# First-layer setup buffers moved into the attention buffers, with half of the mask tiles staged in SBUF and stored during attention

A Trainium2 kernel in raw Bass, reviewed for correctness before it was run.

## The reference

~~~python
import numpy as np
import jax
import jax.numpy as jnp
def _softmax(x, axis=-1):
    return jax.nn.softmax(x, axis=axis)
def _gelu(x):
    return jax.nn.gelu(x, approximate=True)
def _silu(x):
    return jax.nn.silu(x)
def _sigmoid(x):
    return jax.nn.sigmoid(x)
def _layernorm(x, axis=-1, eps=1e-05):
    m = jnp.mean(x, axis=axis, keepdims=True)
    v = jnp.var(x, axis=axis, keepdims=True)
    return (x - m) / jnp.sqrt(v + eps)
def _scatter_add(tgt, idx, src, axis=0):
    return tgt.at[idx].add(src)
def _segment_sum(src, seg, n):
    return jax.ops.segment_sum(src, seg, n)
kernel_name = 'mk_adj_preln_d4_adj_r2_a0f541'
def setup_inputs(seed: int=0):
    np.random.seed(seed)
    _w = jnp.asarray
    def _rec_inputs():
        import jax
        import jax.numpy as jnp
        _gk = jax.random.key(seed)
        x = -0.0005207 + 1.001 * jax.random.normal(jax.random.fold_in(_gk, 1), (2048, 256), jnp.float32)
        _a = jax.random.bernoulli(jax.random.fold_in(_gk, 2), 0.00195312, (2048, 2048))
        _a = jnp.logical_or(_a, jnp.swapaxes(_a, -1, -2))
        _a = jnp.logical_or(_a, jnp.eye(2048, dtype=bool))
        _af = _a.astype(jnp.float32)
        adj = _af
        return (x, adj)
    x, adj = _rec_inputs()
    def _L0_gnn_setup():
        import jax, jax.numpy as jnp
        import numpy as np
        N = 2048
        INPUT_DIM = 256
        KEY_DIM = 64
        OUT_DIM = 256
        N_HEADS = 8
        IDENTITY_BIAS = 0.01
        MASK_VAL = 1e+16
        def _xavier(key, shape, gain=np.sqrt(2.0)):
            std = gain * np.sqrt(2.0 / (shape[-2] + shape[-1]))
            return jax.random.normal(key, shape, dtype=jnp.float32) * np.float32(std)
        key = jax.random.key(seed)
        kx, ka, kk, kq, kv, ko = jax.random.split(key, 6)
        node_matrix = jax.random.normal(kx, (N, INPUT_DIM), dtype=jnp.float32)
        adjacency_matrix = jax.random.bernoulli(ka, 0.01, (N, N)).astype(jnp.float32)
        Wks = _xavier(kk, (N_HEADS, INPUT_DIM, KEY_DIM))
        Wqs = _xavier(kq, (N_HEADS, INPUT_DIM, KEY_DIM))
        Wvs = _xavier(kv, (N_HEADS, INPUT_DIM, KEY_DIM))
        Wo = _xavier(ko, (N_HEADS, KEY_DIM, OUT_DIM))
        return {'node_matrix': node_matrix, 'adjacency_matrix': adjacency_matrix, 'Wks': Wks, 'Wqs': Wqs, 'Wvs': Wvs, 'Wo': Wo}
    _L0_gnn_all = _L0_gnn_setup()
    _L0_gnn_in = {k: v for k, v in _L0_gnn_all.items() if k in ('Wks', 'Wqs', 'Wvs', 'Wo')}
    del _L0_gnn_all
    def _L1_gnn_setup():
        import jax, jax.numpy as jnp
        import numpy as np
        N = 4096
        D = 256
        EPS = 1e-12
        key = jax.random.key(seed)
        k1, k2 = jax.random.split(key)
        cur = jax.random.normal(k1, (N, D), dtype=jnp.float32)
        incidence_m = jax.random.normal(k2, (N, N), dtype=jnp.float32)
        return {'cur': cur, 'incidence_m': incidence_m}
    _L1_gnn_all = _L1_gnn_setup()
    _L1_gnn_in = {k: v for k, v in _L1_gnn_all.items() if k in ()}
    del _L1_gnn_all
    def _L2_gnn_setup():
        import jax, jax.numpy as jnp
        import numpy as np
        N = 4096
        D_IN = 256
        D_OUT = 256
        NEG_BIG = -9000000000000000.0
        key = jax.random.key(seed)
        kx, ka, kw, kb, kn, ke = jax.random.split(key, 6)
        x = jax.random.normal(kx, (N, D_IN), dtype=jnp.float32)
        adj = (jax.random.uniform(ka, (N, N)) > 0.9).astype(jnp.float32)
        stdv = 1.0 / np.sqrt(D_OUT)
        weight = jax.random.uniform(kw, (D_IN, D_OUT), minval=-stdv, maxval=stdv, dtype=jnp.float32)
        bias = jax.random.uniform(kb, (D_OUT,), minval=-stdv, maxval=stdv, dtype=jnp.float32)
        node_w = jax.random.uniform(kn, (D_IN, 1), minval=-1.0, maxval=1.0, dtype=jnp.float32)
        stdv_e = 1.0 / np.sqrt(D_IN)
        edge_w = jax.random.uniform(ke, (D_IN, D_IN), minval=-stdv_e, maxval=stdv_e, dtype=jnp.float32)
        return {'x': x, 'adj': adj, 'weight': weight, 'bias': bias, 'node_w': node_w, 'edge_w': edge_w}
    _L2_gnn_all = _L2_gnn_setup()
    _L2_gnn_in = {k: v for k, v in _L2_gnn_all.items() if k in ('weight', 'bias', 'node_w', 'edge_w')}
    del _L2_gnn_all
    def _L3_gnn_setup():
        import jax, jax.numpy as jnp
        import numpy as np
        AVG_DEG = 32
        key = jax.random.key(seed)
        k1, k2, k3 = jax.random.split(key, 3)
        N, D_IN, D_OUT = (4096, 256, 256)
        x = jax.random.normal(k1, (N, D_IN), dtype=jnp.float32)
        u = jax.random.uniform(k2, (N, N), dtype=jnp.float32)
        A = (u < AVG_DEG / (2.0 * N)).astype(jnp.float32)
        A = A + A.T
        A = jnp.clip(A, 0.0, 1.0) * (1.0 - jnp.eye(N, dtype=jnp.float32))
        W = jax.random.normal(k3, (D_OUT, D_IN), dtype=jnp.float32) * (1.0 / np.sqrt(D_IN))
        b = jnp.zeros((D_OUT,), dtype=jnp.float32)
        return {'x': x, 'A': A, 'W': W, 'b': b}
    _L3_gnn_all = _L3_gnn_setup()
    _L3_gnn_in = {k: v for k, v in _L3_gnn_all.items() if k in ('W', 'b')}
    del _L3_gnn_all
    return {'x': x, 'adj': adj, 'L0_gnn_Wks': _L0_gnn_in['Wks'], 'L0_gnn_Wqs': _L0_gnn_in['Wqs'], 'L0_gnn_Wvs': _L0_gnn_in['Wvs'], 'L0_gnn_Wo': _L0_gnn_in['Wo'], 'L2_gnn_weight': _L2_gnn_in['weight'], 'L2_gnn_bias': _L2_gnn_in['bias'], 'L2_gnn_node_w': _L2_gnn_in['node_w'], 'L2_gnn_edge_w': _L2_gnn_in['edge_w'], 'L3_gnn_W': _L3_gnn_in['W'], 'L3_gnn_b': _L3_gnn_in['b']}
def reference(x, adj, L0_gnn_Wks, L0_gnn_Wqs, L0_gnn_Wvs, L0_gnn_Wo, L2_gnn_weight, L2_gnn_bias, L2_gnn_node_w, L2_gnn_edge_w, L3_gnn_W, L3_gnn_b):
    import jax
    import jax.numpy as jnp
    def _L0_gnn_ref(node_matrix, adjacency_matrix, Wks, Wqs, Wvs, Wo):
        import jax, jax.numpy as jnp
        import numpy as np
        N = 2048
        INPUT_DIM = 256
        KEY_DIM = 64
        OUT_DIM = 256
        N_HEADS = 8
        IDENTITY_BIAS = 0.01
        MASK_VAL = 1e+16
        def _xavier(key, shape, gain=np.sqrt(2.0)):
            std = gain * np.sqrt(2.0 / (shape[-2] + shape[-1]))
            return jax.random.normal(key, shape, dtype=jnp.float32) * np.float32(std)
        n = node_matrix.shape[0]
        kd = Wks.shape[-1]
        eye = jnp.eye(n, dtype=node_matrix.dtype)
        adj = jnp.maximum(adjacency_matrix, eye)
        q = jnp.einsum('nd,hdk->hnk', node_matrix, Wqs)
        k = jnp.einsum('nd,hdk->hnk', node_matrix, Wks)
        v = jnp.einsum('nd,hdk->hnk', node_matrix, Wvs)
        scores = jnp.einsum('hqk,hmk->hqm', q, k) * kd ** (-0.5)
        scores = scores + IDENTITY_BIAS * eye - MASK_VAL * (1.0 - adj)
        att = jax.nn.softmax(scores, axis=-1)
        return jnp.einsum('hqm,hmk,hko->qo', att, v, Wo)
    def _L1_gnn_ref(cur, incidence_m):
        import jax, jax.numpy as jnp
        import numpy as np
        N = 4096
        D = 256
        EPS = 1e-12
        mask = incidence_m > 0
        head = jax.lax.stop_gradient(mask.astype(incidence_m.dtype))
        head = head / jnp.maximum(jnp.sqrt(jnp.sum(head * head, axis=-1, keepdims=True)), EPS)
        inc = incidence_m + head
        edge_fea = inc @ cur
        edge_degree = jnp.sum(inc, axis=-1, keepdims=True)
        return edge_fea / edge_degree
    def _L2_gnn_ref(x, adj, weight, bias, node_w, edge_w):
        import jax, jax.numpy as jnp
        import numpy as np
        N = 4096
        D_IN = 256
        D_OUT = 256
        NEG_BIG = -9000000000000000.0
        node_att = jax.nn.softmax(x @ node_w, axis=0)
        h = x @ edge_w
        e = h @ h.T
        e = jnp.where(adj > 0, e, NEG_BIG)
        edge_att = jax.nn.softmax(e, axis=1)
        combined_att = node_att * edge_att
        support = x @ weight
        output = adj * combined_att @ support
        return output + bias
    def _L3_gnn_ref(x, A, W, b):
        import jax, jax.numpy as jnp
        import numpy as np
        AVG_DEG = 32
        N = A.shape[0]
        A_t = A + jnp.eye(N, dtype=A.dtype)
        deg = jnp.sum(A_t, axis=1)
        d_inv_sqrt = jnp.where(deg > 0, jax.lax.rsqrt(deg), 0.0)
        adj_norm = A_t * d_inv_sqrt[:, None] * d_inv_sqrt[None, :]
        h = adj_norm @ x
        out = h @ W.T + b
        return jax.nn.relu(out)
    h = jnp.maximum(_layernorm(x, axis=-1), 0.0)
    x = x + _L0_gnn_ref(h, adj, L0_gnn_Wks, L0_gnn_Wqs, L0_gnn_Wvs, L0_gnn_Wo)
    h = jnp.maximum(_layernorm(x, axis=-1), 0.0)
    x = x + _L1_gnn_ref(h, adj)
    h = jnp.maximum(_layernorm(x, axis=-1), 0.0)
    x = x + _L2_gnn_ref(h, adj, L2_gnn_weight, L2_gnn_bias, L2_gnn_node_w, L2_gnn_edge_w)
    h = jnp.maximum(_layernorm(x, axis=-1), 0.0)
    x = x + _L3_gnn_ref(h, adj, L3_gnn_W, L3_gnn_b)
    return x
_drawn_inputs = setup_inputs
def setup_inputs(seed=0):
    import zlib
    import numpy as np
    out = dict(_drawn_inputs(seed))
    spreads = {'L3_gnn_b': (0.0, 0.393)}
    factors = {'L2_gnn_weight': 8.0, 'L2_gnn_bias': 4.899, 'L2_gnn_node_w': 21.874, 'L2_gnn_edge_w': 8.0}
    for name, (base, spread) in spreads.items():
        noise = np.random.default_rng([zlib.crc32(name.encode()), seed]).standard_normal(out[name].shape)
        drawn = base * np.exp(spread * noise) if base else spread * noise
        out[name] = jnp.asarray(drawn.astype(out[name].dtype))
    for name, factor in factors.items():
        out[name] = (out[name] * factor).astype(out[name].dtype)
    return out
~~~

## The kernel before

This version passed the check below.

Parts that the change does not touch are left out, as marked.

~~~python
from contextlib import ExitStack
import concourse.bass as bass
from concourse import mybir
F32 = mybir.dt.float32
F16 = mybir.dt.float16
BF16 = mybir.dt.bfloat16
F8 = mybir.dt.float8e4
U16 = mybir.dt.uint16
ALU = mybir.AluOpType
ACT = mybir.ActivationFunctionType
AX_X = mybir.AxisListType.X
RMAX = bass.bass_isa.ReduceOp.max
RADD = bass.bass_isa.ReduceOp.add
P = 128
N = 2048
D = 256
NT = N // P
DC = D // P
H = 8
KD = 64
PAIRS = H // 2
NCH = NT // 2
CQ = 2 * P
UPC = 4
UPP = NCH * UPC
HALF = N // 2
AHEAD = 2
HPP = 6 + 2 * UPP
K_HALF, V_HALF = 2, 8
GRP = 4
VECTOR_GROUP = 3
BIG = 2.0 ** 53
IDENTITY_BIAS = 0.01
LN_EPS = 1e-5
NORM_EPS = 1e-12
LOWEST = -3.0e38
ALL, FIRST, LAST = slice(0, NT), slice(0, NT - 2), slice(NT - 2, NT)
def program(nc, x, adj, Wks, Wqs, Wvs, Wo, weight, bias, node_w, edge_w, W3, b3, out):
    mask_dram = nc.dram_tensor("mask_rows", (NT, P, N), BF16).ap()
    def allocators(ctx):
        def sb(name, shape, dt):
            return ctx.enter_context(nc.sbuf_tensor(name, shape, dt))
        def ps(name, shape, dt=F32):
            return ctx.enter_context(nc.psum_tensor(name, shape, dt))
        def sem(name):
            return ctx.enter_context(nc.semaphore(name))
# ... lines 47 to 59 left out
    nbias = sb("nbias", [P, NT], F32)
    def stand_alone(eng):
        eng.nop(nofuse=True)
    def chained(eng, sem):
# ... lines 64 to 69 left out
    def inverse_root(dve, link, tiles, result, squared_ready, root_ready, n):
# ... lines 71 to 74 left out
        link(nc.vector.tensor_tensor(t, y, y, ALU.mult))
        link(nc.vector.tensor_tensor(t, t, v, ALU.mult))
        link(nc.vector.tensor_scalar(t, t, -0.5, 1.5, ALU.mult, ALU.add))
        link(nc.vector.tensor_tensor(y, y, t, ALU.mult))
    def take_stats(t):
        return nc.vector.bn_stats(stats[:, bass.ds(t, 1), :].rearrange("p t s -> p (t s)"),
                                  acc[:, bass.ds(t, 1), :].rearrange("p t d -> p (t d)"))
    def norm_factors(dve, link, tiles, squared_ready, root_ready, n, scale=None):
        for t in range(tiles.start, tiles.stop):
            last = nc.vector.bn_aggr(meanvar[:, t, :], stats[:, t, :])
        link(last)
        link(nc.vector.tensor_scalar(squared[:, tiles], meanvar[:, tiles, 1], LN_EPS, None, ALU.add))
        inverse_root(dve, link, tiles, rstd, squared_ready, root_ready, n)
        if scale is not None:
            link(nc.vector.tensor_tensor(rstd[:, tiles], rstd[:, tiles], scale[:, tiles], ALU.mult))
        link(nc.vector.scalar_tensor_tensor(out=nbias[:, tiles], in0=meanvar[:, tiles, 0], scalar=-1.0,
                                            in1=rstd[:, tiles], op0=ALU.mult, op1=ALU.mult))
    def take_root(act, tiles, squared_ready, root_ready, n):
        act.wait_ge(squared_ready, n)
# ... lines 94 to 107 left out
            for dc in range(DC):
                for k in range(2):
                    last = nc.tensor.transpose(ps_rows[:, g % 2, dc, k * P:(k + 1) * P],
                                               h[:, 2 * g + k, dc * P:(dc + 1) * P], ident[:])
            last.then_inc(turned, 1)
    def store_turned(dve, hT, ps_rows, turned, evacuated):
        for g in range(NT // 2):
            dve.wait_ge(turned, g + 1)
            nc.vector.tensor_copy(hT[:, :, g * 2 * P:(g + 1) * 2 * P], ps_rows[:, g % 2])\
                .then_inc(evacuated, 1)
    layer0 = ExitStack()
    sb0, ps0, sem0 = allocators(layer0)
    hT = sb0("hT", [P, DC, N], F32)
    w_pair = sb0("w_pair", [P, 3, DC, 2 * KD], F32)
    q_parts = sb0("q_parts", [P, 2, N], F16)
    k_parts = sb0("k_parts", [P, 2, 2, N], F16)
    mask = sb0("mask", [P, 2, N], BF16)
    not_eye = sb0("not_eye", [P, P], BF16)
    ps_s = ps0("ps_s", [P, 2, HALF])
    w_in = sem0("w_in")
    half_full = sem0("half_full")
    half_free = sem0("half_free")
    hi_ready = sem0("hi_ready")
    k_doubled = [sem0(f"k_doubled{half}") for half in range(2)]
    mask_out = [sem0(f"mask_out{k}") for k in range(2)]
    def load_pair(pool, pair):
        for n, w in enumerate((Wqs, Wks, Wvs)):
            for a in range(2):
                pool.dma_start(w_pair[:, n, :, a * KD:(a + 1) * KD],
                               w[bass.ds(2 * pair + a, 1)].rearrange("h (c p) k -> p (h c) k", p=P))\
                    .then_inc(w_in, 16)
    def free_half(pe, pair, n):
        pe.wait_ge(half_free, HPP * pair + n + 1)
    def project(pe, pair, n, half):
        if half == 0 and n == 0:
            pe.wait_ge(w_in, 6 * 16 * (pair + 1))
        free_half(pe, pair, 2 * n + half)
        for c in range(2):
            for dc in range(DC):
                first = half * HALF + c * 512
                last = nc.tensor.matmul(ps_s[:, half, c * 512:(c + 1) * 512], w_pair[:, n, dc, :],
                                        hT[:, dc, first:first + 512], start=(dc == 0), stop=(dc == DC - 1))
        last.then_inc(half_full, 1)
    def hi_parts(act, pair, n, half):
# ... lines 152 to 157 left out
    def lo_parts(dve, pair, n, half):
        dve.wait_ge(hi_ready, 4 * pair + 2 * n + half + 1)
        cols = slice(half * HALF, (half + 1) * HALF)
        for a in range(2):
            if n == 0:
                hi, lo = q_parts[0:KD, a, cols], q_parts[KD:P, a, cols]
            else:
                hi, lo = k_parts[0:KD, a, 0, cols], k_parts[0:KD, a, 1, cols]
            last = nc.vector.scalar_tensor_tensor(out=lo, in0=ps_s[a * KD:(a + 1) * KD, half, :],
                                                  scalar=(KD ** -0.5, 1.0)[n], in1=hi,
                                                  op0=ALU.mult, op1=ALU.subtract)
        last.then_inc(half_free, 1)
    def double_k(sp, pair):
        for half in range(2):
            sp.wait_ge(half_free, HPP * pair + K_HALF + half + 3)
            cols = slice(half * HALF, (half + 1) * HALF)
            sp.dma_start(k_parts[KD:P, :, :, cols], k_parts[0:KD, :, :, cols]).then_inc(k_doubled[half], 16)
    with ExitStack() as ctx:
        sb, ps, sem = allocators(ctx)
        h = sb("h_in", [P, NT, D], F32)
        ident16 = sb("ident16", [P, P], F16)
        adj_in = sb("adj_in", [P, 4, N], F32)
        adj16 = sb("adj16", [P, 2, N], F16)
        ps_adjt = ps("ps_adjt", [P, 2, N], F16)
        ps_rows = ps_s[:, :, 0:512].rearrange("p b (c q) -> p b c q", c=DC)
        x_in = sem("x_in")
        adj_loaded = [sem(f"adj_loaded{k}") for k in range(4)]
        filled, consts = sem("consts_filled"), sem("consts_ready")
        steps, squared_ready, root_ready, stats_ready = (sem(f"{s}_in") for s in ("steps", "sq", "root", "stats"))
        h_ready, turned, evacuated = (sem(f"{s}_in") for s in ("h_ready", "turned", "evacuated"))
        adj_copied = sem("adj_copied")
        masked = sem("masked_in")
        adj_turned = sem("adj_turned")
        adjt_stored = sem("adjt_stored")
        def interleaved(eng, tile, norm, part, tile_first=False, unrolled=False):
            for t in range(2):
                tile(t, t)
            norm()
            for t in range(2, 4):
                tile(t, t)
            for n in range(2):
# ... lines 199 to 207 left out
            else:
                with eng.Fori(2, NT // 4) as i:
                    for k in range(4):
                        tile(4 * i + k, k)
        with nc.Block() as block:
            @block.sync
            def _(sp):
                for k in range(2):
                    sp.sem_inc(mask_out[k], 16)
                def load(t, k):
                    sp.wait_ge(adj_copied, t + 1)
                    sp.dma_start(adj_in[:, k, :], adj[bass.ds(t * P, P), :]).then_inc(adj_loaded[k], 16)
                def store_mask(t, k):
                    sp.wait_ge(masked, t + 3)
                    sp.dma_start(mask_dram[t], mask[:, k, :]).then_inc(mask_out[k], 16)
                sp.dma_start(acc[:], x.rearrange("(t p) d -> p t d", p=P)).then_inc(x_in, 16)
                for t in range(4):
                    load(t, t)
                with sp.Fori(1, NT // 4) as i:
                    for k in range(4):
                        load(4 * i + k, k)
                        store_mask(4 * i + k - 4, k % 2)
                double_k(sp, 0)
                for t in range(NT - 4, NT):
                    store_mask(t, t % 2)
            @block.gpsimd
            def _(pool):
                load_pair(pool, 0)
                nc.gpsimd.memset(ident[:], 0.0).then_inc(filled, 1)
                nc.gpsimd.memset(ident16[:], 0.0).then_inc(filled, 1)
                nc.gpsimd.memset(not_eye[:], 1.0).then_inc(filled, 1)
                pool.wait_ge(filled, 3)
                for m, v in ((ident, 1.0), (ident16, 1.0), (not_eye, 0.0)):
                    nc.gpsimd.affine_select(out=m[:], in_=m[:], compare_op=ALU.not_equal, fill=v, base=0,
                                            pattern=[[-1, P]], channel_multiplier=1).then_inc(consts, 1)
                pool.sem_inc(masked, 2)
                pool.wait_ge(consts, 3)
                def mask_tile(t, k):
                    pool.wait_ge(adj_copied, t + 5)
                    pool.wait_ge(mask_out[k], 8 * (t - k) + 16)
                    stand_alone(pool)
                    nc.gpsimd.tensor_scalar(mask[:, k, :], adj16[:, k, :], -1.0, BIG, ALU.add, ALU.mult)\
                        .then_inc(masked, 1)
                with pool.Fori(0, NT // 2) as i:
                    for k in range(2):
                        mask_tile(2 * i + k, k)
            @block.scalar
            def _(act):
                act.sem_inc(adj_copied, 4)
                def copy_tile(t, slot):
                    k = slot % 2
                    act.wait_ge(adj_loaded[slot], 4 * (t - slot) + 16)
                    act.wait_ge(adj_turned, t + 1)
                    act.wait_ge(masked, t + 1)
                    nc.scalar.activation(adj16[:, k, :], adj_in[:, slot, :], ACT.Copy,
                                         accum_out=deg[:, bass.ds(t, 1)]).then_inc(adj_copied, 1)
                def norm():
                    normalise(act, squared_ready, root_ready, stats_ready, h, h_ready, ALL)
                interleaved(act, copy_tile, norm, lambda n, half: hi_parts(act, 0, n, half), tile_first=True)
            @block.tensor
            def _(pe):
                pe.sem_inc(adj_turned, 2)
                pe.wait_ge(consts, 3)
                def turn_tile(t, slot):
                    k = slot % 2
                    pe.wait_ge(adj_copied, t + 5)
                    pe.wait_ge(adjt_stored, t + 1)
                    for j in range(NT):
                        last = nc.tensor.transpose(ps_adjt[:, k, j * P:(j + 1) * P],
                                                   adj16[:, k, j * P:(j + 1) * P], ident16[:])
                    last.then_inc(adj_turned, 1)
                def norm():
# ... lines 280 to 285 left out
                dve.sem_inc(half_free, 2)
                link = chained(dve, steps)
                dve.wait_ge(x_in, 16)
                for t in range(NT):
                    last = take_stats(t)
                link(last)
                norm_factors(dve, link, ALL, squared_ready, root_ready, 1)
                dve.sem_inc(stats_ready, 1)
                def store_tile(t, slot):
                    dve.wait_ge(adj_turned, t + 3)
                    nc.vector.tensor_copy(adjt[:, t].rearrange("p j q -> p (j q)"),
                                          ps_adjt[:, slot % 2, :], saturate=False).then_inc(adjt_stored, 1)
                interleaved(dve, store_tile, lambda: store_turned(dve, hT, ps_rows, turned, evacuated),
                            lambda n, half: lo_parts(dve, 0, n, half), unrolled=True)
    with ExitStack() as ctx:
        sb, ps, sem = allocators(ctx)
        wo_sb = sb("wo_sb", [P, D], F32)
        v_sb = sb("v_sb", [P, NT, 2 * KD], F32)
        probs = sb("probs", [P, UPC, N], F32)
        probs_t = sb("probs_t", [P, 2, 2, NT, CQ], F32)
        row_max = sb("row_max", [P, UPC, 2], F32)
        neg_max = sb("neg_max", [P, UPC], F32)
        den = sb("den", [P, 2, UPC], F32)
        rden = sb("rden", [P, UPC], F32)
        rden_rows = sb("rden_rows", [P, UPC, KD], F32)
        o_normed = sb("o_normed", [P, CQ], F32)
        ps_t = ps("ps_t", [P, 2, GRP * P])
        ps_o = ps("ps_o", [P, 512])
        ps_x = ps("ps_x", [P, 512])
        wo_in = sem("wo_in")
        mask_in = [sem(f"mask_in{k}") for k in range(2)]
        mask_patched = sem("mask_patched0")
        masked = sem("masked")
        exped = sem("exped")
        group_full = [sem(f"group_full{b}") for b in range(2)]
        group_free = [sem(f"group_free{b}") for b in range(2)]
        pv_done = sem("pv_done")
        rden_ready = sem("rden_ready")
        rden_turned = sem("rden_turned")
        rden_t_ready = sem("rden_t_ready")
        o_ready = sem("o_ready")
        out_ready = sem("out_ready")
        added = sem("added")
        stats_taken = sem("stats_taken")
        norm_steps, squared_ready, root_ready = (sem(f"{s}_tail0") for s in ("steps", "sq", "root"))
        steps = sem("steps0")
        def half_of(u, half):
            return (4 if isinstance(u, int) and u < AHEAD else 6) + 2 * u + half
        def each_chunk(eng, body):
            body(0, 0, True, False)
            with eng.Fori(0, (NCH - 2) // 2) as i:
                body(2 * i + 1, 1, False, False)
                body(2 * i + 2, 0, False, False)
            body(NCH - 1, 1, False, True)
        def each_pair(eng, body):
            with eng.Fori(0, PAIRS - 1) as pair:
                body(pair, False)
            body(PAIRS - 1, True)
        with nc.Block() as block:
            @block.sync
            def _(sp):
                def load_masks(pair, c, written=False):
                    for k in range(2):
                        if written:
                            sp.wait_ge(mask_out[k], 16 * NT // 2 + 16)
                        sp.wait_ge(masked, UPP * pair + UPC * c + 2 * k + 2)
                        sp.dma_start(mask[:, k, :], mask_dram[2 * c + k]).then_inc(mask_in[k], 16)
                load_masks(0, 0, written=True)
                with sp.Fori(1, NCH) as c:
                    load_masks(0, c)
                with sp.Fori(1, PAIRS) as pair:
                    load_masks(pair, 0)
                    double_k(sp, pair)
                    with sp.Fori(1, NCH) as c:
                        load_masks(pair, c)
            @block.gpsimd
            def _(pool):
                def load_wo(pair):
                    pool.dma_start(wo_sb[:], Wo[bass.ds(2 * pair, 2)].rearrange("a k o -> (a k) o"))\
                        .then_inc(wo_in, 16)
                load_wo(0)
                with pool.Fori(1, PAIRS) as pair:
                    pool.wait_ge(half_full, HPP * (pair - 1) + V_HALF + 2)
                    stand_alone(pool)
                    load_pair(pool, pair)
                    pool.wait_ge(out_ready, NCH * pair)
                    stand_alone(pool)
                    load_wo(pair)
            @block.tensor
            def _(pe):
# ... lines 376 to 379 left out
                def project_v(pair, half):
                    free_half(pe, pair, V_HALF + half)
                    for t in range(NT // 2):
                        for dc in range(DC):
                            first = (half * NT // 2 + t) * P
                            last = nc.tensor.matmul(ps_s[:, half, t * P:(t + 1) * P],
                                                    hT[:, dc, first:first + P], w_pair[:, 2, dc, :],
                                                    start=(dc == 0), stop=(dc == DC - 1))
                    last.then_inc(half_full, 1)
# ... lines 389 to 398 left out
                def turn(g, w, grp):
                    pe.wait_ge(group_free[grp % 2], 2 * g + grp // 2 + 1)
                    for k in range(GRP):
                        j = GRP * grp + k
                        last = nc.tensor.transpose(ps_t[:, grp % 2, k * P:(k + 1) * P],
                                                   probs[:, w, j * P:(j + 1) * P], ident[:])
                    last.then_inc(group_full[grp % 2], 1)
                def attend(chunk, parity, js):
                    if js[0] == 0:
                        for b in range(2):
                            pe.wait_ge(group_free[b], 2 * UPC * (chunk + 1) + 1)
                        pe.wait_ge(o_ready, chunk + 1)
                    for j in js:
# ... lines 412 to 445 left out
                def pair_body(pair, last_pair):
                    def chunk_body(c, parity, first, last_chunk):
                        chunk = NCH * pair + c
                        for w in range(UPC):
# ... lines 450 to 483 left out
            def _(act):
                def exponentials(g, w, parity):
                    act.wait_ge(masked, g + UPC + 1)
                    nc.scalar.activation(probs[:, w, :], probs[:, w, :], ACT.Exp, bias=neg_max[:, w:w + 1],
                                         accum_out=den[:, parity, w:w + 1]).then_inc(exped, 1)
                def copy_group(g, w, parity, grp):
                    act.wait_ge(group_full[grp % 2], 2 * g + grp // 2 + 9)
                    first_j = GRP * grp
                    nc.scalar.activation(
                        probs_t[:, parity, w % 2, first_j:first_j + GRP, w // 2 * P:(w // 2 + 1) * P],
                        ps_t[:, grp % 2, :].rearrange("p (j q) -> p j q", q=P), ACT.Copy)\
                        .then_inc(group_free[grp % 2], 1)
                def copy_rden(chunk):
                    act.wait_ge(rden_turned, chunk + 1)
                    nc.scalar.activation(o_normed[:], ps_x[:, 0:CQ], ACT.Copy).then_inc(rden_t_ready, 1)
                for w in range(AHEAD):
                    exponentials(w, w, 0)
                def pair_body(pair, last_pair):
                    def chunk_body(c, parity, first, last_chunk):
                        chunk = NCH * pair + c
                        act.wait_ge(pv_done, chunk + 1)
                        for w in range(UPC):
                            g = UPC * chunk + w
                            ahead = not last_chunk or w < UPC - AHEAD
                            if w == 2 and not first:
                                copy_rden(chunk - 1)
                            for grp in range(GRP):
                                if grp != VECTOR_GROUP:
                                    copy_group(g, w, parity, grp)
                                if not ahead and not last_pair and grp % 2 == 1:
                                    hi_parts(act, pair + 1, w - (UPC - AHEAD), grp // 2)
                            if ahead:
                                exponentials(g + AHEAD, (w + AHEAD) % UPC, (parity + (w + AHEAD) // UPC) % 2)
                    each_chunk(act, chunk_body)
                    if last_pair:
                        take_root(act, FIRST, squared_ready, root_ready, 1)
                    copy_rden(NCH * pair + NCH - 1)
                    if not last_pair:
                        for w in range(AHEAD):
                            exponentials(UPP * (pair + 1) + w, w, 0)
                each_pair(act, pair_body)
            @block.vector
            def _(dve):
                dve.sem_inc(masked, 4)
                dve.sem_inc(o_ready, 1)
                dve.sem_inc(added, 1)
                def copy_v(pair):
                    for half in range(2):
                        dve.wait_ge(half_full, HPP * pair + V_HALF + half + 1)
                        nc.vector.tensor_copy(v_sb[:, half * NT // 2:(half + 1) * NT // 2, :],
                                              ps_s[:, half, :].rearrange("p (t k) -> p t k", k=2 * KD))\
                            .then_inc(half_free, 1)
                def admit_diagonal(pair, q_tile, k):
                    dve.wait_ge(mask_in[k], 16 * NCH * pair + 8 * (q_tile - k) + 16)
                    diag = mask[:, k, bass.ds(q_tile * P, P)]
                    nc.vector.tensor_tensor(diag, diag, not_eye[:], ALU.mult).then_inc(mask_patched, 1)
                    dve.wait_ge(mask_patched, NT * pair + q_tile + 1)
                def mask_half(pair, u, w, half):
                    dve.wait_ge(half_full, HPP * pair + half_of(u, half) + 1)
                    if half == 0:
                        for b in range(2):
                            dve.wait_ge(group_full[b], 2 * (UPP * pair + u) + 2)
                    stand_alone(dve)
                    nc.vector.tensor_tensor_reduce(
                        probs[:, w, half * HALF:(half + 1) * HALF], ps_s[:, half, :],
                        mask[:, w // 2, half * HALF:(half + 1) * HALF], 1.0, LOWEST, ALU.add, ALU.max,
                        row_max[:, w, half:half + 1]).then_inc(half_free, 1)
                def finish_mask(pair, u, w, q_tile):
                    dve.wait_ge(half_free, HPP * pair + half_of(u, 1) + 3)
                    nc.vector.tensor_reduce(neg_max[:, w:w + 1], row_max[:, w, :], AX_X, ALU.max, negate=True)
                    diag = probs[:, w, bass.ds(q_tile * P, P)]
                    nc.vector.scalar_tensor_tensor(out=diag, in0=ident[:], scalar=IDENTITY_BIAS, in1=diag,
                                                   op0=ALU.mult, op1=ALU.add).then_inc(masked, 1)
                def mask_unit(pair, w):
                    if w == 0:
# ... lines 559 to 562 left out
                def copy_group(g, w, parity, grp):
                    dve.wait_ge(group_full[grp % 2], 2 * g + grp // 2 + 9)
                    first_j = GRP * grp
                    nc.vector.tensor_copy(
                        probs_t[:, parity, w % 2, first_j:first_j + GRP, w // 2 * P:(w // 2 + 1) * P],
                        ps_t[:, grp % 2, :].rearrange("p (j q) -> p j q", q=P)).then_inc(group_free[grp % 2], 1)
                def spread_rden(chunk, parity):
                    nc.vector.reciprocal(rden[:], den[:, parity, :]).then_inc(steps, 1)
                    dve.wait_ge(steps, chunk + 1)
                    nc.vector.tensor_copy(rden_rows[:], rden[:].unsqueeze(2).to_broadcast([P, UPC, KD]))\
                        .then_inc(rden_ready, 1)
                def normalise_out(chunk):
                    dve.wait_ge(pv_done, chunk + 3)
                    dve.wait_ge(rden_t_ready, chunk + 1)
                    nc.vector.tensor_tensor(o_normed[:], ps_o[:, 0:CQ], o_normed[:], ALU.mult).then_inc(o_ready, 1)
                def add_out(chunk, c, last_pair):
                    dve.wait_ge(out_ready, chunk + 1)
                    rows = acc[:, bass.ds(2 * c, 2), :]
                    nc.vector.tensor_tensor(rows, ps_x[:].rearrange("p (t d) -> p t d", d=D), rows, ALU.add)\
                        .then_inc(added, 1)
                    if last_pair:
# ... lines 584 to 590 left out
                def pair_body(pair, last_pair):
                    def chunk_body(c, parity, first, last_chunk):
                        chunk = NCH * pair + c
                        dve.wait_ge(pv_done, chunk + 1)
                        for w in range(UPC):
                            g = UPC * chunk + w
                            ahead = not last_chunk or w < UPC - AHEAD
                            u2, w2 = UPC * c + w + AHEAD, (w + AHEAD) % UPC
                            if w == 0 and not first:
                                spread_rden(chunk - 1, 1 - parity)
                            if ahead and w2 % 2 == 0:
                                admit_diagonal(pair, 2 * c + (w + AHEAD) // 2, w2 // 2)
                            for k in range(2):
                                if ahead:
                                    mask_half(pair, u2, w2, k)
                                if ahead and k == 1:
                                    finish_mask(pair, u2, w2, 2 * c + (w + AHEAD) // 2)
                                if k == VECTOR_GROUP // 2:
                                    copy_group(g, w, parity, VECTOR_GROUP)
                                if not ahead and not last_pair:
                                    lo_parts(dve, pair + 1, w - (UPC - AHEAD), k)
                                if w == 3 and k == 0 and not first:
                                    normalise_out(chunk - 1)
                            if w == 3 and not first:
                                add_out(chunk - 1, c - 1, last_pair)
                    each_chunk(dve, chunk_body)
                    final = NCH * pair + NCH - 1
                    spread_rden(final, 1)
                    if last_pair:
                        dve.wait_ge(stats_taken, NCH - 1)
                        norm_factors(dve, chained(dve, norm_steps), FIRST, squared_ready, root_ready, 1)
                    normalise_out(final)
                    if not last_pair:
                        for w in range(AHEAD):
                            mask_unit(pair + 1, w)
                    add_out(final, NCH - 1, last_pair)
                    if not last_pair:
                        copy_v(pair + 1)
                each_pair(dve, pair_body)
                dve.wait_ge(stats_taken, NCH)
    layer0.close()
    late = ExitStack()
    sb, _, _ = allocators(late)
    h = sb("h", [P, NT, D], F32)
# ... lines 635 to 658 left out
    with ExitStack() as ctx:
        sb, ps, sem = allocators(ctx)
        EARLY = 6
        inv_norm = sb("inv_norm", [P, NT], F32)
        inc_scale = sb("inc_scale", [P, NT], F32)
        h_parts = sb("h_parts1", [P, NT, 2, D], F16)
        slots = sb("slots1", [P, 2, NT, P], F8)
        ps_g = ps("ps_g1", [P, EARLY + 2, 2 * D])
# ... lines 667 to 743 left out
    with ExitStack() as ctx:
        sb, ps, sem = allocators(ctx)
        PARTS = ((0, 0), (0, 1), (1, 0))
# ... lines 747 to 789 left out
        E_HALF, SUPPORT_HALF = 0, 6
# ... lines 791 to 798 left out
        with nc.Block() as block:
            @block.sync
            def _(sp):
# ... lines 802 to 806 left out
                with sp.Fori(0, NT // 2) as i2:
                    for k in range(2):
                        sp.wait_ge(masked, 2 * i2 + k + 1)
                        sp.dma_start(mask[:, k, :], mask_dram[2 * i2 + k]).then_inc(mask_in[k], 16)
            @block.gpsimd
            def _(pool):
                pool.wait_ge(max_ready, 1)
                nc.gpsimd.partition_all_reduce(node_max[:, 1:2], node_max[:, 0:1], P, RMAX).then_inc(all_max, 1)
                pool.wait_ge(node_exp, 1)
                nc.gpsimd.partition_all_reduce(node_sum[:, 1:2], node_sum[:, 0:1], P, RADD).then_inc(all_sum, 1)
            @block.tensor
            def _(pe):
# ... lines 819 to 865 left out
                def attend(t, k, half):
# ... lines 867 to 875 left out
                    if half == 1:
                        last.then_inc(pv_done, 1)
                def round_body(t, k, first, more):
                    for half in range(2):
                        if more:
# ... lines 881 to 890 left out
            def _(act):
# ... lines 892 to 898 left out
                def exponentials(t, k):
                    act.wait_ge(masked, t + 3)
                    nc.scalar.activation(probs[:, k, :], probs[:, k, :], ACT.Exp, bias=neg_max[:, k:k + 1],
                                         accum_out=den[:, k:k + 1]).then_inc(exped, 1)
# ... lines 903 to 909 left out
                nc.scalar.activation(node_att[:], logits[:], ACT.Exp, bias=node_max[:, 2:3],
                                     accum_out=node_sum[:, 0:1]).then_inc(node_exp, 1)
                def round_body(t, k, first, more):
                    act.wait_ge(pv_done, t + 1)
                    for half in range(2):
# ... lines 915 to 923 left out
            def _(dve):
# ... lines 925 to 953 left out
                def finish_mask(t, k):
                    dve.wait_ge(half_free, half_of(t, 1) + 3)
                    nc.vector.tensor_reduce(neg_max[:, k:k + 1], row_max[:, k, :], AX_X, ALU.max, negate=True)\
                        .then_inc(masked, 1)
                for half in range(2):
                    mask_half(0, 0, half)
# ... lines 960 to 980 left out
                link(nc.vector.tensor_scalar(has_edge[:], deg[:], 1.0, None, ALU.min))
                def round_body(t, k, first, more):
                    dve.wait_ge(pv_done, t + 1)
                    for half in range(2):
# ... lines 985 to 990 left out
                        nc.vector.tensor_tensor(probs_t[:, k, 1, tiles, :],
                                                ps_t[:].rearrange("p (j q) -> p j q", q=P),
                                                probs_t[:, k, 0, tiles, :], ALU.subtract).then_inc(t_free, 1)
                    if first:
                        dve.wait_ge(all_sum, 1)
# ... lines 996 to 1001 left out
                    nc.vector.tensor_tensor(row_scale[:, bass.ds(t, 1)], rden[:, k:k + 1],
                                            node_att[:, bass.ds(t, 1)], ALU.mult).then_inc(scale_steps, 1)
                    if not first:
                        add_tile(t - 1, 1 - k)
                def add_tile(t, k):
# ... lines 1007 to 1010 left out
                    nc.vector.scalar_tensor_tensor(out=rows, in0=ps_o[:, k, 0:D], scalar=scale, in1=rows,
                                                   op0=ALU.mult, op1=ALU.add).then_inc(half_added, 1)
                    dve.wait_ge(half_added, t + 1)
                    nc.vector.scalar_tensor_tensor(out=rows, in0=ps_o[:, k, D:2 * D], scalar=scale, in1=rows,
                                                   op0=ALU.mult, op1=ALU.add).then_inc(added, 1)
                    dve.wait_ge(added, t + 3)
                    take_stats(t).then_inc(stats_taken, 1)
# ... lines 1018 to 1022 left out
    with ExitStack() as ctx:
# ... lines 1024 to 1052 left out
        with nc.Block() as block:
# ... lines 1054 to 1062 left out
            @block.gpsimd
            def _(pool):
                for n in range(2):
                    fetch_tile(pool, AHEAD3 + n, slots[:, n], fetched[n])
                fetch = (NT - AHEAD3) // 2
                with pool.Fori(1, fetch) as i:
                    for n in range(2):
                        pool.wait_ge(gathered, AHEAD3 + 2 * i + n - 1)
                        stand_alone(pool)
                        fetch_tile(pool, AHEAD3 + 2 * i + n, slots[:, n], fetched[n])
                pool.wait_ge(gathered, NT - 2)
                fetch_tile(pool, NT - 1, slots[:, 0], fetched[0])
            @block.tensor
# ... lines 1076 to 1116 left out
            def _(dve):
# ... lines 1118 to 1133 left out
                def finish(t, n):
# ... lines 1135 to 1137 left out
                    nc.vector.scalar_tensor_tensor(out=linear[:, k, :], in0=ps_f[:, k, 0:D],
                                                   scalar=d_root[:, bass.ds(t, 1)], in1=b3_rows[:],
                                                   op0=ALU.mult, op1=ALU.add).then_inc(linear_ready, 1)
                    dve.wait_ge(linear_ready, t + 1)
                    nc.vector.scalar_tensor_tensor(out=rows, in0=linear[:, k, :], scalar=0.0, in1=rows,
                                                   op0=ALU.max, op1=ALU.add).then_inc(rows_ready, 1)
                add_up(0, 0)
                def round_body(t, n, more):
# ... lines 1146 to 1151 left out
_INS = ['x', 'adj', 'L0_gnn_Wks', 'L0_gnn_Wqs', 'L0_gnn_Wvs', 'L0_gnn_Wo', 'L2_gnn_weight', 'L2_gnn_bias',
        'L2_gnn_node_w', 'L2_gnn_edge_w', 'L3_gnn_W', 'L3_gnn_b']
def kernel(**inputs):
# ... lines 1155 to 1160 left out
    for name in _INS:
        a = _np.ascontiguousarray(inputs[name])
        arrays[f"in_{name}_dram"] = a
        args.append(nc.dram_tensor(f"in_{name}_dram", a.shape, _mybir.dt.from_np(a.dtype), kind="ExternalInput").ap())
    args.append(nc.dram_tensor("out_dram", (N, D), F32, kind="ExternalOutput").ap())
# ... lines 1166 to 1169 left out
~~~

## The change

The setup block's large buffers (`h`, `adj16`, `adj_in`) become views of `probs` and `probs_t`, which are now allocated once for the whole first layer. The freed parity-1 half of `probs_t` holds the last eight mask tiles, so Pool can produce them without waiting for mask stores to drain. Those eight tiles go to `mask_dram` at the start of the attention block, while chunk 0 uses only parity 0. The aim is to shorten the setup block by hiding half of the mask stores.

~~~diff
--- before.py
+++ after.py
@@ -122,8 +122,12 @@
     q_parts = sb0("q_parts", [P, 2, N], F16)
     k_parts = sb0("k_parts", [P, 2, 2, N], F16)
     mask = sb0("mask", [P, 2, N], BF16)
     not_eye = sb0("not_eye", [P, P], BF16)
+    probs = sb0("probs", [P, UPC, N], F32)
+    probs_t = sb0("probs_t", [P, 2, 2, NT, CQ], F32)
+    STAGED = 8
+    staged = probs_t[:, 1].rearrange("p a j q -> p (a j q)").bitcast(BF16).rearrange("p (t n) -> p t n", n=N)
     ps_s = ps0("ps_s", [P, 2, HALF])
     w_in = sem0("w_in")
     half_full = sem0("half_full")
     half_free = sem0("half_free")
@@ -173,12 +177,12 @@
             cols = slice(half * HALF, (half + 1) * HALF)
             sp.dma_start(k_parts[KD:P, :, :, cols], k_parts[0:KD, :, :, cols]).then_inc(k_doubled[half], 16)
     with ExitStack() as ctx:
         sb, ps, sem = allocators(ctx)
-        h = sb("h_in", [P, NT, D], F32)
+        h = probs[:, 0:2, :].rearrange("p a (t d) -> p (a t) d", d=D)
+        adj16 = probs[:, 2, :].bitcast(F16).rearrange("p (k n) -> p k n", n=N)
+        adj_in = probs_t[:, 0].rearrange("p a (b j) q -> p (a b) (j q)", b=2)
         ident16 = sb("ident16", [P, P], F16)
-        adj_in = sb("adj_in", [P, 4, N], F32)
-        adj16 = sb("adj16", [P, 2, N], F16)
         ps_adjt = ps("ps_adjt", [P, 2, N], F16)
         ps_rows = ps_s[:, :, 0:512].rearrange("p b (c q) -> p b c q", c=DC)
         x_in = sem("x_in")
         adj_loaded = [sem(f"adj_loaded{k}") for k in range(4)]
@@ -222,15 +226,15 @@
                     sp.dma_start(mask_dram[t], mask[:, k, :]).then_inc(mask_out[k], 16)
                 sp.dma_start(acc[:], x.rearrange("(t p) d -> p t d", p=P)).then_inc(x_in, 16)
                 for t in range(4):
                     load(t, t)
-                with sp.Fori(1, NT // 4) as i:
+                with sp.Fori(1, (NT - STAGED) // 4 + 1) as i:
                     for k in range(4):
                         load(4 * i + k, k)
                         store_mask(4 * i + k - 4, k % 2)
+                for t in range(NT - STAGED + 4, NT):
+                    load(t, t % 4)
                 double_k(sp, 0)
-                for t in range(NT - 4, NT):
-                    store_mask(t, t % 2)
             @block.gpsimd
             def _(pool):
                 load_pair(pool, 0)
                 nc.gpsimd.memset(ident[:], 0.0).then_inc(filled, 1)
@@ -241,17 +245,19 @@
                     nc.gpsimd.affine_select(out=m[:], in_=m[:], compare_op=ALU.not_equal, fill=v, base=0,
                                             pattern=[[-1, P]], channel_multiplier=1).then_inc(consts, 1)
                 pool.sem_inc(masked, 2)
                 pool.wait_ge(consts, 3)
-                def mask_tile(t, k):
-                    pool.wait_ge(adj_copied, t + 5)
-                    pool.wait_ge(mask_out[k], 8 * (t - k) + 16)
-                    stand_alone(pool)
-                    nc.gpsimd.tensor_scalar(mask[:, k, :], adj16[:, k, :], -1.0, BIG, ALU.add, ALU.mult)\
-                        .then_inc(masked, 1)
-                with pool.Fori(0, NT // 2) as i:
+                def mask_tile(k, out):
+                    nc.gpsimd.tensor_scalar(out, adj16[:, k, :], -1.0, BIG, ALU.add, ALU.mult).then_inc(masked, 1)
+                with pool.Fori(0, (NT - STAGED) // 2) as i:
                     for k in range(2):
-                        mask_tile(2 * i + k, k)
+                        pool.wait_ge(adj_copied, 2 * i + k + 5)
+                        pool.wait_ge(mask_out[k], 16 * i + 16)
+                        stand_alone(pool)
+                        mask_tile(k, mask[:, k, :])
+                for n in range(STAGED):
+                    pool.wait_ge(adj_copied, NT - STAGED + n + 5)
+                    mask_tile(n % 2, staged[:, n, :])
             @block.scalar
             def _(act):
                 act.sem_inc(adj_copied, 4)
                 def copy_tile(t, slot):
@@ -300,10 +306,8 @@
     with ExitStack() as ctx:
         sb, ps, sem = allocators(ctx)
         wo_sb = sb("wo_sb", [P, D], F32)
         v_sb = sb("v_sb", [P, NT, 2 * KD], F32)
-        probs = sb("probs", [P, UPC, N], F32)
-        probs_t = sb("probs_t", [P, 2, 2, NT, CQ], F32)
         row_max = sb("row_max", [P, UPC, 2], F32)
         neg_max = sb("neg_max", [P, UPC], F32)
         den = sb("den", [P, 2, UPC], F32)
         rden = sb("rden", [P, UPC], F32)
@@ -313,8 +317,9 @@
         ps_o = ps("ps_o", [P, 512])
         ps_x = ps("ps_x", [P, 512])
         wo_in = sem("wo_in")
         mask_in = [sem(f"mask_in{k}") for k in range(2)]
+        staged_out = sem("staged_out")
         mask_patched = sem("mask_patched0")
         masked = sem("masked")
         exped = sem("exped")
         group_full = [sem(f"group_full{b}") for b in range(2)]
@@ -346,12 +351,15 @@
             def _(sp):
                 def load_masks(pair, c, written=False):
                     for k in range(2):
                         if written:
-                            sp.wait_ge(mask_out[k], 16 * NT // 2 + 16)
+                            sp.wait_ge(mask_out[k], 16 * (NT - STAGED) // 2 + 16)
                         sp.wait_ge(masked, UPP * pair + UPC * c + 2 * k + 2)
                         sp.dma_start(mask[:, k, :], mask_dram[2 * c + k]).then_inc(mask_in[k], 16)
                 load_masks(0, 0, written=True)
+                for n in range(STAGED):
+                    sp.dma_start(mask_dram[NT - STAGED + n], staged[:, n, :]).then_inc(staged_out, 16)
+                sp.wait_ge(staged_out, 16 * STAGED)
                 with sp.Fori(1, NCH) as c:
                     load_masks(0, c)
                 with sp.Fori(1, PAIRS) as pair:
                     load_masks(pair, 0)
@@ -513,8 +521,10 @@
                                 if not ahead and not last_pair and grp % 2 == 1:
                                     hi_parts(act, pair + 1, w - (UPC - AHEAD), grp // 2)
                             if ahead:
                                 exponentials(g + AHEAD, (w + AHEAD) % UPC, (parity + (w + AHEAD) // UPC) % 2)
+                        if first:
+                            act.wait_ge(staged_out, 16 * STAGED)
                     each_chunk(act, chunk_body)
                     if last_pair:
                         take_root(act, FIRST, squared_ready, root_ready, 1)
                     copy_rden(NCH * pair + NCH - 1)
@@ -612,8 +622,10 @@
                                 if w == 3 and k == 0 and not first:
                                     normalise_out(chunk - 1)
                             if w == 3 and not first:
                                 add_out(chunk - 1, c - 1, last_pair)
+                        if first:
+                            dve.wait_ge(staged_out, 16 * STAGED)
                     each_chunk(dve, chunk_body)
                     final = NCH * pair + NCH - 1
                     spread_rden(final, 1)
                     if last_pair:
~~~

## The check

The check is the build for the chip, then a run in the instruction-level simulator with its race detector on. The run must end, and the outputs must be finite and agree with the reference within bounds. The ways it can end:

A. it passes
B. a data race: two accesses to the same memory (SBUF, PSUM or DRAM) that nothing orders, a PSUM bank conflict among them
C. a semaphore race: a wait that different increments can meet, or an increment or clear that is not ordered with a wait and can change what the wait sees
D. deadlock or hang: instructions wait on each other for ever, whether the build finds the cycle, the simulator stops, or the run times out
E. NaN or inf turns up in an output or on the way
F. wrong values: finite, but they differ from the reference by more than the check allows
G. a read of memory that was never written or still holds another tile's data, or an access out of bounds
H. the build refuses the kernel: no space, an operand or instruction that the hardware rules do not allow, or a check of the builder such as low-precision accumulation
I. the chip stops the program with an error

## The review, before the run

**Views.**
- `probs` is 4×2048 fp32. `h` takes rows 0–1 (4096 = 16×256).
- `adj16` takes row 2, where 2048 fp32 becomes 4096 fp16 = 2×2048. The two views are disjoint.
- `probs_t[:, 0]` is 2×16×256 fp32, and `adj_in` regroups it as 4×2048.
- `probs_t[:, 1]` is 8192 fp32 = 16384 bf16 = 8×2048, exactly `STAGED` tiles.
- Every merge is contiguous, and each dtype change acts on a unit-step last dimension.

**Space.** The attention block holds the same tensors as before, so its peak does not move. Setup now holds `probs` and `probs_t` (96 KiB) plus `ident16`. That is less than attention, which adds `v_sb` and the smaller tensors.

**Setup, SP.** `Fori(1, (NT - STAGED) // 4 + 1)` is `Fori(1, 3)`. It loads tiles 4–11 and stores 0–7. The tail loads 12–15 with `t % 4`. `load` waits `adj_copied >= t + 1`, which after the preset of 4 means tile t−4 is copied. `store_mask` waits `masked >= t + 3`, which after the preset of 2 means tile t.

**Setup, Pool.**
- Four trips cover tiles 0–7. `mask_out[k] >= 16 * i + 16` equals the old `8 * (t - k) + 16`.
- The staged loop covers tiles 8–15, waits `adj_copied >= t + 5`, and picks `n % 2 = t % 2`.
- Each staged slot is written once, so no free-slot wait is needed.
- Act's `masked >= t + 1` still protects `adj16` before reuse, because staged tiles keep incrementing `masked`.

No cycle appears. The staged loop waits only on Act, and Act's `copy_tile` needs tile t loaded and tile t−2 masked and turned.

**Stores and reloads.** `mask_out[k]` ends at 16 + 4·16 = 80, and the new wait is `16 * 8 // 2 + 16 = 80`. `load_masks(0, 0)` reads only DRAM tiles 0 and 1. The eight staged stores then write tiles 8–15. SP waits `staged_out >= 128` before loading any later chunk, so the DRAM read follows the write. That wait is for the total of all eight DMAs, so sharing one semaphore is unambiguous.

**Reuse of `probs_t[:, 1]`.** Its only writers are the two `copy_group` functions with parity 1. `each_chunk` starts with `body(0, 0, True, False)`, so chunk 0 writes parity 0 only. Act and DVE both wait `staged_out` after the w loop of that chunk, before the first parity-1 body. Later pairs repeat the wait against a value that stays at 128. In chunk 0 the ahead exponentials touch parity 1 of `den` only.

**Reuse of `probs` and `probs_t[:, 0]`.** PE's reads of `h` precede DVE's `turned` waits. PE's reads of `adj16` precede `adj_turned`, which `store_tile` awaits. Act's reads of `adj_in` precede the staged mask tiles and the block end.

**Least trusted place.** The old tail made SP wait for `masked` up to 18. Now nobody waits for its last two increments. The staged store's read of Pool's last writes, and DVE's overwrite of `adj16` in `probs[:, 2]`, are ordered only by the end of `nc.Block()`.

The old version already left increments unobserved at that boundary. `adjt_stored` is waited only to 16 (`t + 1`). It must be preset above 0 for tile 0 to start, so its last increments were also unobserved when that semaphore's scope closed. An all-engine barrier with drains covers both new pairs. If it did not cover Pool's completion, this would be a data race.

**Other checks.** `half_free`, `double_k`, `mask_in` and PSUM use are unchanged in count. SP reaches `double_k(sp, 0)` after load 15, which needs tile 11 copied, and its producers do not depend on it within setup. The mask arithmetic and bf16 output are the same, so values should match the old version. The remaining build risk is the size-changing `bitcast` on a sliced view.

Chances: A 0.86, B 0.05, C 0.01, D 0.02, E 0.01, F 0.01, G 0.01, H 0.03, I 0.00.

Forecast: A

## The result

The version passed the check.

## Which parts matter

Each of these was run through the same check:

- the change without its part at lines 230 to 253 (from `double_k(sp, 0)`) of the kernel before: deadlocked ("DeadlockException: Deadlock detected! / simulate(): machine quiescent with 9 timeline(s) still parked — deadlock: /   core 0 I-149: parked on SemWait { wait: SyncWait { sync_type: semaphore, id: 123, ant_name: Some("masked_in"), wait_mode: sem_ge_imm, wait_value: Some(15), wait_reg: None }, receive_overhead_ns: 0 }")
- the change without its part at lines 350 to 354 (from `sp.wait_ge(mask_out[k], 16 * NT // 2 + 16)`) of the kernel before: deadlocked ("DeadlockException: Deadlock detected! / simulate(): machine quiescent with 45 timeline(s) still parked — deadlock: /   core 0 I-3021: parked on DeviceAcquire { device: Engine { engine: Activation, component: WAIT_STAGE }, role: OTHER, parts: DeviceParts { mask: 65535, mode: 0 } }")
- the change without its part at lines 517 to 616 (from `each_chunk(act, chunk_body)`) of the kernel before: passed the check

## Why

**Counts between setup and attention.** `Fori(1, (NT - STAGED) // 4 + 1)` makes two trips, loading tiles 4 to 11 and storing tiles 0 to 7. Each `mask_out[k]` starts at 16 and receives four stores, so it ends at 80. The new wait `16 * (NT - STAGED) // 2 + 16` is also 80.

The run without lines 350 to 354 kept the old wait, `16 * NT // 2 + 16`, which is 144. It is SP's first wait in the attention block, and only the setup block raises `mask_out`, so nothing could meet it. That part also drops the staged stores, so the run does not separate the two effects. The quoted line names the Activation engine, one of 45 parked timelines; that SP is the root is worked out from the counts.

**Pool and SP in setup.** The old Pool loop waits `8 * (t - k) + 16` on `mask_out[k]`, so it can reuse a `mask` slot only after a store. The new staged loop has no such wait, because each `staged[:, n, :]` is written once.

The run without lines 230 to 253 keeps SP's shortened loop but restores Pool's old loop and SP's old tail of stores. By its range, that part also contains the added loads of tiles 12 to 15, so they are missing too. The counts show a cycle:
- Pool, at tile 10, needs `mask_out[0]` at 96. It stands at 80, because tile 8 is no longer stored.
- SP, past its shortened loop and past `double_k(sp, 0)`, is at the old tail's first store, tile 12. It waits `masked >= 12 + 3`, the quoted 15.
- The store that would raise `mask_out[0]` to 96 lies behind that wait, and the increment SP needs lies behind Pool's. Each waits for the other.
- Tile 12 is also not loaded in this run, so `masked` could not reach 15 in any case; the run does not separate the two effects.

**DRAM tiles 8 to 15.** SP issues the eight stores and then `sp.wait_ge(staged_out, 16 * STAGED)` before any load of a later chunk. The wait is for the full 128. The page "DMA: Bandwidth & Descriptors" of the Trainium skill says a partial count on a semaphore shared by DMAs in flight does not tell which data has landed. Waiting for less than 128 would be such a slip; not run.

**Reuse of `probs_t[:, 1]`.** Chunk 0 runs with parity 0. The first parity-1 `copy_group` must follow the staged stores' reads. The added Act and DVE waits say so directly, yet the run without lines 517 to 616 passed. The order already exists through other semaphores:
- In chunk 0 at w = 2, DVE calls `admit_diagonal` for tile 2 and waits `mask_in[0] >= 8 * 2 + 16`, which is 32.
- SP issues that second load only after `staged_out` reaches 128.
- At the same w, Act runs `exponentials(4, ...)` and waits `masked >= 9`. DVE reaches 9 in `finish_mask` of unit 4, after that admission.

Both engines are therefore held before chunk 0 ends. If SP's wait moved below `load_masks(0, 1)`, this chain would vanish; not run.

**Other views.** `h` takes rows 0 and 1 of `probs` and `adj16` takes row 2. `adj_in` fills `probs_t[:, 0]` and `staged` fills `probs_t[:, 1]` exactly, as 8×2048 bf16. Placing `staged` over `adj_in` would have overlapped live loads; not run.

**Not settled.** Pool's last two increments of `masked`, to 17 and 18, have no waiter. SP's stores of those staged tiles, and DVE's overwrite of `adj16`, follow them, as far as the printed lines show, only through the end of the block. The full version passed with the race detector on, but no run isolates that boundary. No timing was shown.

## On a chip

The pass does not show whether the end of `nc.Block()` waits for Pool's last staged tiles to land on a chip, and what the block emits there is not shown. The page "PSUM — Partial Sum Buffer" of the Trainium skill says a sequencer-only instruction can run before earlier engine work completes, while a drain waits for the engine to go idle.

## The review in hindsight

The forecast was right. The deciding step was the counting: "`mask_out[k]` ends at 16 + 4·16 = 80, and the new wait is `16 * 8 // 2 + 16 = 80`", together with Pool's waits and SP's wait for all of `staged_out`. Two of the left-out runs deadlocked in these parts.

There is one unsupported statement and one incomplete step. Under reuse of `probs_t[:, 1]`, the review correctly offers "Act and DVE both wait `staged_out`" as the ordering. The run without those waits passed. Following `admit_diagonal` for tile 2 back to SP's `load_masks(0, 1)` would have shown that they are redundant.

The sentence "An all-engine barrier with drains covers both new pairs" is the unsupported statement: it is stated as fact, though no printed line shows what the block end emits. The review's next sentence does name the data race that would follow otherwise. The review rightly named this as the least trusted place.

## What to carry to other kernels

When a change moves some transfers out of a loop, recount every semaphore those transfers raise, and change producer, consumer and any wait in a later block together; the two runs that restored an old wait on a recounted semaphore deadlocked here, though each also dropped added transfers. When a buffer is reused under a new role, trace the order through existing semaphores as well as through the added waits, since an added wait may be redundant. When several DMAs in flight together share one semaphore, wait for their full total.
